# A change to a kernel

A Trainium2 kernel in raw Bass. Each change is traced through the code before it is run; then its result is given, and at the end why.

## The inputs

The reference program's inputs, by name, type and shape:

~~~text
x: float32 [8, 128, 128]
ctx_1024: float32 [8, 128, 128]
mask_BxS2_bk0: bool [8, 128]
g_xattn: float32 [4]
g_ffn: float32 [4]
L0_xattn_Wq: float32 [128, 128]
L0_xattn_bq: float32 [128]
L0_xattn_Wk: float32 [128, 128]
L0_xattn_bk: float32 [128]
L0_xattn_Wv: float32 [128, 128]
L0_xattn_bv: float32 [128]
L0_xattn_Wo: float32 [128, 128]
L0_xattn_bo: float32 [128]
L0_ffn_router_weight: float32 [16, 128]
L0_ffn_e_bias: float32 [16]
L0_ffn_gate_w: float32 [16, 64, 128]
L0_ffn_up_w: float32 [16, 64, 128]
L0_ffn_down_w: float32 [16, 128, 64]
L0_ffn_sh_gate_w: float32 [128, 128]
L0_ffn_sh_up_w: float32 [128, 128]
L0_ffn_sh_down_w: float32 [128, 128]
L1_xattn_Wq: float32 [128, 128]
L1_xattn_bq: float32 [128]
L1_xattn_Wk: float32 [128, 128]
L1_xattn_bk: float32 [128]
L1_xattn_Wv: float32 [128, 128]
L1_xattn_bv: float32 [128]
L1_xattn_Wg: float32 [128, 128]
L1_xattn_bg: float32 [128]
L1_xattn_Wo: float32 [128, 128]
L1_xattn_bo: float32 [128]
L1_ffn_W_fc: float32 [512, 128]
L1_ffn_b_fc: float32 [512]
L1_ffn_A_fc: float32 [16, 128]
L1_ffn_B_fc: float32 [512, 16]
L1_ffn_W_proj: float32 [128, 512]
L1_ffn_b_proj: float32 [128]
L1_ffn_A_proj: float32 [16, 512]
L1_ffn_B_proj: float32 [128, 16]
L2_xattn_ln_m_w: float32 [128]
L2_xattn_ln_m_b: float32 [128]
L2_xattn_ln_l_w: float32 [128]
L2_xattn_ln_l_b: float32 [128]
L2_xattn_Wq: float32 [128, 512]
L2_xattn_Wkv: float32 [128, 1024]
L2_xattn_Wout: float32 [512, 128]
L2_ffn_gate_w: float32 [8, 128]
L2_ffn_w1: float32 [8, 128, 128]
L2_ffn_b1: float32 [8, 128]
L2_ffn_w2: float32 [8, 128, 128]
L2_ffn_b2: float32 [8, 128]
L2_ffn_w3: float32 [8, 128, 128]
L2_ffn_b3: float32 [8, 128]
L2_ffn_sw1: float32 [256, 128]
L2_ffn_sw2: float32 [256, 128]
L2_ffn_sw3: float32 [128, 256]
L3_xattn_in_proj_weight: float32 [384, 128]
L3_xattn_in_proj_bias: float32 [384]
L3_xattn_out_w: float32 [128, 128]
L3_xattn_out_b: float32 [128]
L3_ffn_gate_w: float32 [64, 128]
L3_ffn_gate_bias: float32 [64]
L3_ffn_eg_w: float32 [64, 64, 128]
L3_ffn_eu_w: float32 [64, 64, 128]
L3_ffn_ed_w: float32 [64, 128, 64]
L3_ffn_sg_w: float32 [128, 128]
L3_ffn_su_w: float32 [128, 128]
L3_ffn_sd_w: float32 [128, 128]
~~~

## The kernel

This version passes the check below. Parts that the changes do not touch are left out, as marked.

~~~python
import math
import concourse.bass as bass
from concourse import mybir
from contextlib import ExitStack
def flamingo_kernel(nc, a, out):
    f32, f32r, bf16 = mybir.dt.float32, mybir.dt.float32r, mybir.dt.bfloat16
    ACT, ALU, X = mybir.ActivationFunctionType, mybir.AluOpType, mybir.AxisListType.X
    ds = bass.ds
    P, T, B = 128, 1024, 8
    HALF = T // 2
    BH = B // 2
    HEADS, HD = 16, 8
# ... lines 13 to 17 left out
    with ctx:
# ... lines 19 to 25 left out
        latents = sb("latents", [P, B, 2, P])
        ident = sb("ident", [P, P])
# ... lines 28 to 55 left out
        v1 = arena[:, 3072:4096].rearrange("p (b d) -> p b d", b=B)
        k2 = arena[:, 0:8192].rearrange("p (m b k) -> p m b k", m=4, b=B)
        q2 = arena[:, 8192:12288].rearrange("p (m t) -> p m t", m=4)
        v2 = arena[:, 12288:20480].rearrange("p (t s d) -> p t s d", t=2 * B, d=64)
# ... lines 60 to 65 left out
        v_ones = sb("v_ones", [P, B, 512])
# ... lines 67 to 97 left out
        bank = [ctx.enter_context(nc.psum_tensor(f"bank{n}", [P, 512], f32)) for n in range(8)]
# ... lines 99 to 125 left out
        NORMS = []
        NORM_OF = {}
        for s in range(8):
            NORM_OF[s] = [len(NORMS)]
# ... lines 130 to 137 left out
        a_k, a_k_rows, a_q, a_q_rows = (signal(n) for n in ("a_k", "a_k_rows", "a_q", "a_q_rows"))
# ... lines 139 to 149 left out
        UNITS = B * QUADS
# ... lines 151 to 158 left out
        m_logit, m_score, m_comb, m_combT, m_combE = (
            signal(n) for n in ("m_logit", "m_score", "m_comb", "m_comb_t", "m_comb_evac"))
# ... lines 161 to 221 left out
        def over_batches(engine, batch):
            batch(0, 0)
            batch(1, 1)
            with engine.Fori(1, B // 2 - 1) as pair:
                batch(2 * pair, 0)
                batch(2 * pair + 1, 1)
            batch(B - 2, 0)
            batch(B - 1, 1)
# ... lines 230 to 235 left out
        def _(sp):
# ... lines 237 to 239 left out
            load(ident[:, :], a["ident"], in_ident)
# ... lines 241 to 285 left out
        def _(pool):
# ... lines 287 to 297 left out
            spread_columns(2, ident[:, :])
# ... lines 299 to 327 left out
                        if not (last and k == 7):
                            hidden_rest(k, v + k, True)
                        if k in (1, 2):
                            rest(k + 1, q + k + 1)
                        if k in (5, 6) and not last:
                            rest(k - 5, q + k - 1)
                over_rounds(pool, m, round_)
            quantised = [0]
            def step(ins):
                quantised[0] += 1
                ins.then_inc(d_step, 1)
                pool.wait_ge(d_step, quantised[0])
            def fake_quantise(n, k):
                w = ffn_weights(n)
                s1, i1_, n1 = w_scale[:, n:n + 1], w_inv[:, n:n + 1], w_neg[:, n:n + 1]
                q, e = diag[:, 0, :], diag[:, 1, :]
                if k == 0:
                    if n == 0:
                        pool.wait_ge(d_scaled, 1)
                    step(nc.gpsimd.tensor_scalar(q, w, i1_, None, ALU.mult))
                if k == 1:
                    step(nc.gpsimd.tensor_scalar(e, q, n1, None, ALU.mult))
                if k == 2:
                    step(nc.gpsimd.tensor_tensor(e, e, w, ALU.add))
                if k == 3:
                    step(nc.gpsimd.tensor_scalar(e, e, i1_, None, ALU.mult))
                if k == 4:
                    step(nc.gpsimd.tensor_tensor(q, e, q, ALU.add))
                if k == 5:
                    step(nc.gpsimd.tensor_scalar(q, q, ROUND, ROUND, ALU.add, ALU.subtract))
                if k == 6:
                    step(nc.gpsimd.tensor_scalar(q, q, 127.0, -128.0, ALU.min, ALU.max))
                if k == 7:
                    step(nc.gpsimd.tensor_scalar(e, q, s1, None, ALU.mult))
                if k == 8:
                    step(nc.gpsimd.tensor_tensor(e, e, w, ALU.subtract))
                if k == 9:
                    step(nc.gpsimd.tensor_tensor(w, w, e, ALU.add))
            def attn(before):
                with pool.Fori(0, B) as b:
                    pool.wait_ge(update_ready, before + b + 1)
                    xs = x[:, :, :].rearrange("p c t -> p (c t)")
                    dst = xs[:, ds(b * P, P)]
                    nc.gpsimd.tensor_tensor(dst, dst, upd[:, 0:P], ALU.add).then_inc(x_updated, 1)
            pool.wait_ge(d_rowmax, 2)
            nc.gpsimd.partition_all_reduce(w_max[:, 2:4], w_max[:, 0:2], P, REDUCE_MAX).then_inc(d_max, 1)
            for b in range(B):
                pool.wait_ge(update_ready, b + 1)
                dst = x[:, b // BH, b % BH * P:b % BH * P + P]
                nc.gpsimd.tensor_tensor(dst, dst, upd[:, 0:P], ALU.add).then_inc(x_updated, 1)
                for k in range(3 * b, min(3 * b + 3, QUANTISED)):
                    fake_quantise(k // 10, k % 10)
            pool.wait_ge(in_mats3, 16)
            pool.wait_ge(a_q, 8)
            spread_columns(0, mats3[:, 0:P])
            spread_columns(1, mats3[:, P:2 * P])
            moe(MOE[0])
            for c in range(2):
                pool.wait_ge(xc_mul, c + 1)
                nc.gpsimd.tensor_scalar(latent_half(0)(c), ctx_cen[:, c, :].rearrange("p (b t) -> p b t", b=BH),
                                        col(LNMW), col(LNMB), ALU.mult, ALU.add).then_inc(xc_out, 1)
            with pool.Fori(0, B) as b:
                pool.wait_ge(update_ready, u_count(4) + b + 1)
                xs = x[:, :, :].rearrange("p c t -> p (c t)")
                dst = xs[:, ds(b * P, P)]
                nc.gpsimd.tensor_tensor(dst, dst, upd[:, 0:P], ALU.add).then_inc(x_updated, 1)
            for e in range(8):
                for c in range(2):
                    pool.wait_ge(e_v, 2 * e + c + 1)
                    if e == 0:
                        pool.wait_ge(e_z, 2)
                    if e > 0:
                        pool.wait_ge(e_y, 2 * (e - 1) + c + 1)
                    nc.gpsimd.tensor_tensor(cen[:, c, :], cen[:, c, :], wc[:, c, :], ALU.add)\
                        .then_inc(e_y, 1)
            attn(u_count(6))
            moe(MOE[1])
        @block.tensor
        def _(pe):
            mm = nc.tensor.matmul
# ... lines 408 to 413 stand in the diff
                    pe.wait_ge(x_updated, x_count(s - 1, c))
                if kind == "x" and s == 0:
                    pe.wait_ge(in_x, 16)
                if i > 0:
                    pe.wait_ge(ln_out, 2 * (i - 1) + c + 1)
                mm(bank[c][:, :], centre[:, :], src(c), start=True, stop=True).then_inc(ln_centred, 1)
            def norm_var(i, c):
                pe.wait_ge(ln_sq, 2 * i + c + 1)
                for j in range(BH):
                    last = mm(bank[2 + c][:, j:j + 1], sq[:, c, j * P:j * P + P], mean_w[:, :],
                              start=True, stop=True)
                last.then_inc(ln_var, 1)
            def norm_spread(i, c):
                pe.wait_ge(ln_inv, 2 * i + c + 1)
                for j in range(BH):
                    last = nc.tensor.transpose(bank[2 + c][:, j * P:j * P + P],
                                               rstd[:, c, j:j + 1].to_broadcast([P, P]), ident[:, :])
                last.then_inc(ln_spread, 1)
            def norm_means(i):
                for c in range(2):
                    norm_stats(i, c)
            def norm_rest(i):
                for c in range(2):
# ... lines 437 to 444 stand in the diff
                    last = mm(bank[7][:, 8 * m_:8 * m_ + 8], wide_w[2][:, m_ * P:m_ * P + P], cols[:, 0:8],
                              start=True, stop=True)
                last.then_inc(a_bias, 1)
            def k_rows_of(inst, n, to):
                c, m_ = n // 4, n % 4
                masked = inst == 0
                ins = mm(to[:, :], spread_w[:, 0, m_ * P:m_ * P + P], context[:, c, :], start=True,
                         stop=not masked)
                if masked:
                    ins = mm(to[:, :], mask_at[:, :], mask_neg[:, c * HALF:c * HALF + HALF], start=False, stop=True)
                ins.then_inc(a_k, 1)
            def q_rows_of(inst, c):
                if c == 0:
                    pe.wait_ge(a_q_rows, 8 * inst)
                for m_ in range(4):
                    if c == 1:
                        pe.wait_ge(a_q_rows, 8 * inst + m_ + 1)
                    mm(bank[4 + m_][:, :], spread_w[:, 1, m_ * P:m_ * P + P], xn[:, c, :],
                       start=True, stop=True).then_inc(a_q, 1)
            def attn_v(inst, c, to):
                for j in range(BH):
                    last = mm(to[:, j * P:j * P + P], context[:, c, j * P:j * P + P],
                              A_MATS[inst][:, 2 * P:3 * P], start=True, stop=True)
                last.then_inc(a_vproj, 1)
            def attn(inst):
                base, tb, yb = UNITS * inst, B * inst, B * inst
                w = A_MATS[inst]
                def scores(b, p):
                    if b == 0 and p == 0:
                        pe.wait_ge(a_q_rows, 8 * inst + 4)
                        pe.wait_ge(a_k_rows, 8 * inst + 8)
                    if b == B // 2 and p == 0:
                        pe.wait_ge(a_q_rows, 8 * inst + 8)
                    if b > 0:
                        pe.wait_ge(a_sub, base + 4 * b + 2 * p - 2)
                    for m_ in range(QUADS):
                        for i in range(2):
                            r = 2 * p + i
                            rows = slice(32 * r, 32 * r + 32)
                            ins = mm(bank[r][:, m_ * P:m_ * P + P], q_rows[rows, m_, b * P:b * P + P],
                                     k_rows[rows, m_, b * P:b * P + P], start=True, stop=True)
                            if m_ == QUADS - 1:
                                ins.then_inc(a_s, 1)
                def transposes(b, u):
                    n = 4 * b + u
                    pe.wait_ge(a_exp, base + n + 1)
                    if n >= 2:
                        pe.wait_ge(a_ev, base + n - 1)
                    for m_ in range(QUADS):
                        last = nc.tensor.transpose(bank[4 + u % 2][:, m_ * P:m_ * P + P],
                                                   wb[:, u % 2, m_ * P:m_ * P + P], ident[:, :])
                    last.then_inc(a_tr, 1)
                def probs_v(b, u):
                    pe.wait_ge(a_ev, base + 4 * b + u + 1)
                    g, e = u // 2, u % 2
                    if u == 0:
                        if b == 0:
                            pe.wait_ge(a_vtok, 2 * inst + 2)
                        else:
                            pe.wait_ge(a_ocopy, tb + b)
                    for m_ in range(QUADS):
                        h = 8 * g + 2 * m_ + e
                        last = mm(bank[6][32 * m_:32 * m_ + 32, g * P:g * P + P],
                                  v_ones[:, b, 32 * h:32 * h + 32], wc[:, e, m_ * P:m_ * P + P],
                                  start=(e == 0), stop=(e == 1))
                    last.then_inc(a_pv, 1)
                def tail(b, u):
                    if u == 1:
                        pe.wait_ge(a_ocopy, tb + b + 1)
                        if b > 0:
                            pe.wait_ge(update_ready, u_count(A_STAGE[inst]) + b)
                        for g in range(2):
                            last = nc.tensor.transpose(bank[7][:, g * P:g * P + P], o_sb[:, g, :], ident[:, :])
                        last.then_inc(a_turned, 1)
                    if u == 2:
                        pe.wait_ge(a_norm, tb + b + 1)
                        nc.tensor.transpose(bank[7][:, 2 * P:3 * P], o_tok[:, :], ident[:, :]).then_inc(a_back, 1)
                    if u == 3:
                        pe.wait_ge(a_ofm, yb + b + 1)
                        mm(bank[7][:, 3 * P:4 * P], w[:, 3 * P:4 * P], o_fm[:, 0, :], start=True, stop=True)\
                            .then_inc(a_y, 1)
# ... lines 526 to 531 stand in the diff
                        if u % 2 == 1 and b + 1 < B:
                            scores(b + 1, u // 2)
                        transposes(b, u)
                        if u > 0:
                            probs_v(b, u - 1)
                        elif b > 0:
                            probs_v(b - 1, 3)
# ... lines 539 to 546 stand in the diff
                    .then_inc(o_bias, 1)
            def moe(m):
                n, u0, q0 = m["n"], m["u0"], m["q0"]
                for c in range(2):
                    pe.wait_ge(ln_out, 2 * NORM_OF[m["stage"]][0] + c + 1)
                    for j in range(BH):
                        last = mm(bank[4 + c][:, j * P:j * P + P], xn[:, c, j * P:j * P + P],
                                  m["mats"][:, m["at"]:m["at"] + P], start=True, stop=True)
                    last.then_inc(m_logit, 1)
                def product(out, w, w_rest, x_, x_rest, start=True, stop=True):
                    mm(out, w, x_, start=start, stop=False)
                    mm(out, w, x_rest, start=False, stop=False)
                    return mm(out, w_rest, x_, start=False, stop=stop)
                def gate_up(slot, c, k, unit, pair):
                    pe.wait_ge(m_w_lo, pair + 1)
                    if not isinstance(unit, int) or unit >= u0 + 4:
                        pe.wait_ge(m_t, unit - 2 * n - 3)
                    elif unit >= u0 + 2:
                        pe.wait_ge(m_h, unit - 1)
                    for col_, bank_, done in ((0, bank[k % 2], m_g), (P, bank[2 + k % 2], m_u)):
                        product(bank_[:, :], w_hi[:, slot, col_:col_ + P], w_lo[:, slot, col_:col_ + P],
                                xn_hi[:, c, :], xn_lo[:, c, :]).then_inc(done, 1)
                def weight(slot, c, k, unit):
                    if not isinstance(unit, int) or unit >= u0 + 4:
                        pe.wait_ge(m_h, unit - 1)
                    mm(bank[4 + k % 2][:, :], w_hi[:, slot, 384:512], comb_t[:, c * HALF:c * HALF + HALF],
                       start=True, stop=True).then_inc(m_cb, 1)
                def down(slot, c, k, unit, start=False, stop=False):
                    pe.wait_ge(m_h_lo, unit + 1)
                    product(bank[6 + c][:, :], w_hi[:, slot, 256:384], w_lo[:, slot, 256:384],
                            h_hi[:, k % 2, :], h_lo[:, k % 2, :], start, stop).then_inc(m_down, 1)
                def combine_t(c):
                    pe.wait_ge(m_comb, 4 * n + 2)
                    for j in range(BH):
                        last = nc.tensor.transpose(bank[4 + c][:, j * P:j * P + P],
                                                   comb_pieces[:, BH * c + j, :], ident[:, :])
                    last.then_inc(m_combT, 1)
                def round_(i, first, last):
                    v = u0 + 2 + 8 * i
                    for k, (slot, c) in enumerate(ORDER):
                        if not (first and k < 4):
                            gate_up(slot, c, k, v + k, q0 + 1 + 4 * i + slot)
                        weight(slot, c, k, v + k)
                        if k >= 2:
                            down(*ORDER[k - 2], k, v + k - 2, stop=last and k == 7)
                        elif not first:
                            down(*ORDER[k + 6], k, v + k - 2)
# ... lines 594 to 603 stand in the diff
                    combine_t(c)
                pe.wait_ge(m_combE, 4 * n + 2)
                over_rounds(pe, m, round_)
                for k in (6, 7):
                    down(*ORDER[k], k, u0 + m["units"] - 8 + k, stop=(k == 7))
            pe.wait_ge(prepared, 1)
            keep_busy(11, bank[7])
            pe.wait_ge(prepared, 5)
            norm_means(0)
            for c in range(2):
                norm_var(0, c)
            pe.wait_ge(in_ctx, 48)
            pe.wait_ge(w_spread, 2)
            pe.wait_ge(pool_ready, 4)
            bias_spread()
            for c in range(2):
                norm_spread(0, c)
            pe.wait_ge(w_spread, 4)
            pe.wait_ge(a_mask, 1)
            def k0(n):
                if n >= 3:
                    pe.wait_ge(a_k_rows, n - 2)
                k_rows_of(0, n, bank[4 + n % 3])
            for n in range(4):
                k0(n)
            bias_through_o(0)
            pe.wait_ge(w_spread, 6)
            pe.wait_ge(a_k_rows, 4)
            pe.wait_ge(ln_out, 1)
            pe.wait_ge(tgb_ready, 3)
            q_rows_of(0, 0)
            pe.wait_ge(a_q_rows, 3)
            for n in range(4, 8):
                k0(n)
            for c in range(2):
                pe.wait_ge(a_k_rows, 7 + c)
                attn_v(0, c, bank[4 + c])
# ... lines 641 to 647 stand in the diff
            norm(NORM_OF[2][0])
            pe.wait_ge(x_updated, x_count(1, 1))
            for c in range(2):
                mm(bank[6 + c][:, :], w[:, P:2 * P], context[:, c, :], start=True, stop=True)\
                    .then_inc(b_proj, 1)
            for c in range(2):
                pe.wait_ge(ln_out, 2 * NORM_OF[2][0] + c + 1)
                mm(bank[2 + c][:, :], w[:, 0:P], xn[:, c, :], start=True, stop=True).then_inc(b_proj, 1)
            for c in range(2):
                pe.wait_ge(b_evac, 3 + c)
                for j in range(BH):
                    last = mm(bank[c][:, j * P:j * P + P], q1[:, c, j * P:j * P + P],
                              k1[:, c, j * P:j * P + P], start=True, stop=True)
                last.then_inc(b_s, 1)
            for c in range(2):
                for j in range(BH):
                    last = mm(bank[4 + c][:, j * P:j * P + P], context[:, c, j * P:j * P + P],
                              w[:, 2 * P:3 * P], start=True, stop=True)
                last.then_inc(b_v, 1)
            for c in range(2):
                mm(bank[6 + c][:, :], w[:, 3 * P:4 * P], xn[:, c, :], start=True, stop=True)\
                    .then_inc(b_proj, 1)
            pe.wait_ge(b_p, 1)
            mm(bank[0][:, :], lora[:, 0:P], lora[:, P:5 * P], start=True, stop=True).then_inc(d_lora, 1)
            pe.wait_ge(b_p, 2)
            for j in range(4):
                last = mm(bank[1][:, j * P:j * P + P], lora[:, 5 * P + j * P:5 * P + j * P + P],
                          lora[:, 9 * P:10 * P], start=True, stop=True)
            last.then_inc(d_lora, 1)
            for c in range(2):
                mm(bank[2 + c][:, :], centre[:, :], context[:, c, :], start=True, stop=True).then_inc(xc_centred, 1)
            for c in range(2):
                pe.wait_ge(b_vev, c + 1)
                pe.wait_ge(b_n, c + 1)
                for j in range(BH):
                    last = nc.tensor.transpose(bank[4 + c][:, j * P:j * P + P],
                                               wb[:, c, j * P:j * P + P], ident[:, :])
                last.then_inc(b_tr, 1)
            for c in range(2):
                pe.wait_ge(b_evac, 5 + c)
                pe.wait_ge(b_pt, c + 1)
                for j in range(BH):
                    last = mm(bank[6 + c][:, j * P:j * P + P], v1[:, BH * c + j, :],
                              wc[:, c, j * P:j * P + P], start=True, stop=True)
                last.then_inc(b_pv, 1)
            pe.wait_ge(d_w, 2)
            for c in range(2):
                pe.wait_ge(b_ctx, c + 1)
                mm(bank[c][:, :], w[:, 4 * P:5 * P], wa[:, c, :], start=True, stop=True)\
                    .then_inc(b_y, 1)
            for c in range(2):
                pe.wait_ge(xc_sq, c + 1)
                for j in range(BH):
                    last = mm(bank[4 + c][:, j:j + 1], ctx_sq[:, c, j * P:j * P + P], mean_w[:, :],
                              start=True, stop=True)
                last.then_inc(xc_var, 1)
            norm_means(NORM_OF[3][0])
            pe.wait_ge(xc_cen, 2)
            norm_rest(NORM_OF[3][0])
            for c in range(2):
                pe.wait_ge(xc_inv, c + 1)
                for j in range(BH):
                    last = nc.tensor.transpose(bank[4 + c][:, j * P:j * P + P],
                                               rstd_ctx[:, c, j:j + 1].to_broadcast([P, P]), ident[:, :])
                last.then_inc(xc_spread, 1)
            for c in range(2):
                pe.wait_ge(ln_out, 2 * NORM_OF[3][0] + c + 1)
            def up(m_):
                f, c = m_ // 2, m_ % 2
                if m_ >= 4:
                    pe.wait_ge(d_act, m_ - 3)
                elif m_ >= 2:
                    pe.wait_ge(xc_mul, m_ - 1)
                mm(bank[2 + m_ % 4][:, :], mats1[:, (5 + f) * P:(6 + f) * P], xn[:, c, :],
                   start=True, stop=True).then_inc(d_up, 1)
            up(0)
            up(1)
            for m_ in range(8):
                f, c = m_ // 2, m_ % 2
                if m_ + 2 < 8:
# ... lines 728 to 734 left out
            i4 = NORM_OF[4][0]
            norm(i4)
# ... lines 737 to 776 left out
            def transposes2(b, u):
# ... lines 778 to 781 left out
                for k in range(4):
                    last = nc.tensor.transpose(bank[4 + u % 2][:, k * P:k * P + P],
                                               wb[:, u % 2, k * P:k * P + P], ident[:, :])
# ... lines 785 to 807 left out
            for b in range(B):
# ... lines 809 to 811 left out
                if b + 1 < B:
# ... lines 813 to 818 left out
                if b + 1 < B:
                    scores2(b + 1, 1)
                transposes2(b, 3)
            probs_v2(B - 1, 1)
            through_o2(B - 1)
            w = mats2
            pe.wait_ge(w_spread, 10)
            pe.wait_ge(l_ofm, B)
# ... lines 827 to 833 left out
            norm_means(NORM_OF[5][0])
            for c in range(2):
                norm_var(NORM_OF[5][0], c)
            k1_rows(2)
            k1_rows(3)
            for c in range(2):
                norm_spread(NORM_OF[5][0], c)
            for c in range(2):
                pe.wait_ge(ln_out, 2 * NORM_OF[5][0] + c + 1)
                for j in range(BH):
                    last = mm(bank[4 + c][:, j * P:j * P + P], xn[:, c, j * P:j * P + P],
                              w[:, 16 * P:17 * P], start=True, stop=True)
                last.then_inc(m_logit, 1)
            for n in range(4, 8):
                k1_rows(n)
            def shared_down(k):
                f, c = k // 2, k % 2
                pe.wait_ge(e_sh, k + 1)
                if k < 2:
                    pe.wait_ge(a_k_rows, 15 + k)
                mm(bank[6 + c][:, :], w[:, (21 + f) * P:(22 + f) * P], wc[:, c, :],
                   start=(f == 0), stop=(f == 1)).then_inc(e_zd, 1)
            def combine_t2(c):
                pe.wait_ge(m_comb, 2 + c + 1)
                for j in range(BH):
                    last = nc.tensor.transpose(
                        bank[4 + c][:, :].bitcast(bf16)[:, j * P:j * P + P],
                        comb_pieces2[:, BH * c + j, :], ident_bf[:, :])
                last.then_inc(m_combT, 1)
            for f in range(2):
                for c in range(2):
                    k = 2 * f + c
                    if k >= 2:
                        pe.wait_ge(e_sh, k - 1)
                    mm(bank[c][:, :], w[:, (17 + f) * P:(18 + f) * P], xn[:, c, :],
                       start=True, stop=True).then_inc(e_h1, 1)
                    mm(bank[2 + c][:, :], w[:, (19 + f) * P:(20 + f) * P], xn[:, c, :],
                       start=True, stop=True).then_inc(e_x3, 1)
                    if k == 3:
                        combine_t2(0)
                    if k >= 1:
                        shared_down(k - 1)
            shared_down(3)
            def late(e, c):
                pe.wait_ge(e_h, 2 * e + c + 1)
                if (e, c) != (0, 0):
                    pe.wait_ge(e_v, 2 * e + c)
                mm(bank[6][:, :], ring[:, e % 4, 2 * P:3 * P], wb[:, c, :], start=True, stop=True)\
                    .then_inc(e_x2, 1)
            def weight(k):
                e, c = k // 2, k % 2
                if k < 2:
                    pe.wait_ge(m_combE, 3 + k)
                if k >= 1:
                    pe.wait_ge(e_xs, k)
                mm(bank[4][:, :], select2[:, e, 0, :], comb_t2[:, c * HALF:c * HALF + HALF],
                   start=True, stop=True).then_inc(e_wb, 1)
            weight(0)
            for k in range(16):
                e, c = k // 2, k % 2
                if 1 <= k < 15:
                    weight(k + 1)
                pe.wait_ge(w_in[e % 4], fills2(e))
                pe.wait_ge(e_xs, k + 1)
                if k >= 2:
                    pe.wait_ge(e_h, k - 1)
                    pe.wait_ge(e_x3b, k - 1)
                mm(bank[c][:, :], ring[:, e % 4, 0:P], wa[:, c, :], start=True, stop=True)\
                    .then_inc(e_h1, 1)
                mm(bank[2 + c][:, :], ring[:, e % 4, P:2 * P], wa[:, c, :], start=True, stop=True)\
                    .then_inc(e_x3, 1)
                if k == 0:
                    combine_t2(1)
                    weight(1)
                if k >= 1:
                    late((k - 1) // 2, (k - 1) % 2)
                    pe.wait_ge(e_u, k)
                mm(bank[5][:, :], select2[:, e, 1, :], comb_t2[:, c * HALF:c * HALF + HALF],
                   start=True, stop=True).then_inc(e_mk, 1)
            late(7, 1)
            i6 = NORM_OF[6][0]
            pe.wait_ge(e_v, 16)
            pe.wait_ge(e_z, 2)
# ... lines 917 to 930 stand in the diff
            fn = nc.scalar.activation
            def norm_means(i):
                if i != NORM_OF[3][0]:
                    nc.scalar.preload_act_table(ACT.Sqrt)
                for c in range(2):
                    act.wait_ge(ln_centred, 2 * i + c + 1)
                    fn(sq[:, c, :], bank[c][:, :], ACT.Square).then_inc(ln_sq, 1)
            def norm_rest(i):
                for c in range(2):
                    act.wait_ge(ln_var, 2 * i + c + 1)
                    twice = i == NORM_OF[4][0]
                    fn(rstd[:, c, :], bank[2 + c][:, 0:BH], ACT.Sqrt, bias=(eps2_col if twice else eps_col)[:, :],
                       scale=1.0 + EPS if twice else 1.0).then_inc(ln_std, 1)
            def norm(i):
                norm_means(i)
                norm_rest(i)
            def k_rows_out(inst, n, src):
                c, m_ = n // 4, n % 4
                act.wait_ge(a_k, 8 * inst + n + 1)
                fn(k_rows[:, m_, c * HALF:c * HALF + HALF], src[:, :], ACT.Identity,
                   bias=bias_rows[:, m_, 4 * inst:4 * inst + 1]).then_inc(a_k_rows, 1)
            def q_rows_out(inst, c):
                for m_ in range(4):
                    act.wait_ge(a_q, 8 * inst + 4 * c + m_ + 1)
                    fn(q_rows[:, m_, c * HALF:c * HALF + HALF], bank[4 + m_][:, :], ACT.Identity,
                       bias=bias_rows[:, m_, 4 * inst + 1:4 * inst + 2]).then_inc(a_q_rows, 1)
            def v_token_major(inst, c, src):
                act.wait_ge(a_vproj, 2 * inst + c + 1)
                fn(v_wide[:, 32 * c:32 * c + 32, 0:4:3, 0:HD],
                   src[:, :].rearrange("p (n e d) -> p n e d", e=2, d=HD), ACT.Copy).then_inc(a_vtok, 1)
            def update(s, src, n, width):
                if n is not None:
                    act.wait_ge(x_updated, n)
                if s in (0, 2, 3, 6):
                    fn(upd[:, 0:width], src, ACT.Identity, bias=tgb[:, s:s + 1], scale=tg[:, s:s + 1])\
                        .then_inc(update_ready, 1)
                else:
                    fn(upd[:, 0:width], src, ACT.Copy, scale=tg[:, s:s + 1]).then_inc(update_ready, 1)
            def units(base, s, before, scale, y_before, turned):
                back, y = bank[7][:, 2 * P:3 * P], bank[7][:, 3 * P:4 * P]
                def exp(b, u):
                    act.wait_ge(a_sub, base + 4 * b + u + 1)
                    if base > 0 or beyond(b, 1) or u > 1:
                        act.wait_ge(a_tr, base + 4 * b + u - 1)
                    fn(wb[:, u % 2, :], wa[:, u % 2, :], ACT.Exp, scale=scale).then_inc(a_exp, 1)
                def evac(b, u):
                    act.wait_ge(a_tr, base + 4 * b + u + 1)
                    if base > 0 or beyond(b, 1) or u > 1:
                        act.wait_ge(a_pv, base + 4 * b + u - 1)
                    fn(wc[:, u % 2, :], bank[4 + u % 2][:, :], ACT.Copy).then_inc(a_ev, 1)
                def copy_o(b):
                    act.wait_ge(a_pv, base + 4 * b + 4)
                    if turned > 0 or beyond(b, 1):
                        act.wait_ge(a_turned, turned + b)
                    fn(o_sb[:, 0:2, :], bank[6][:, 0:2 * P], ACT.Copy).then_inc(a_ocopy, 1)
                def copy_back(b):
                    act.wait_ge(a_back, y_before + b + 1)
                    if y_before > 0 or beyond(b, 1):
                        act.wait_ge(a_y, y_before + b)
                    fn(o_fm[:, 0, :], back, ACT.Copy).then_inc(a_ofm, 1)
                def batch_update(b):
                    act.wait_ge(a_y, y_before + b + 1)
                    update(s, y, before + b if before > 0 or beyond(b, 1) else None, P)
                def batch(b, odd):
                    for u in range(4):
                        if u < 3:
                            exp(b, u + 1)
                        elif not (isinstance(b, int) and b == B - 1):
                            exp(b + 1, 0)
                        if u == 0 and beyond(b, 2):
                            batch_update(b - 2)
                        if u == 3 and beyond(b, 1):
                            copy_back(b - 1)
                        evac(b, u)
                        if u == 0 and beyond(b, 1):
                            copy_o(b - 1)
                exp(0, 0)
                over_batches(act, batch)
                batch_update(B - 2)
                copy_o(B - 1)
                copy_back(B - 1)
                batch_update(B - 1)
            def attn2():
# ... lines 1014 to 1038 left out
                for n in range(4 * B):
                    b, u = n // 4, n % 4
                    if n + 1 < 4 * B:
# ... lines 1042 to 1047 left out
                copy_o2(B - 1)
                update2(B - 1)
            def moe(m):
# ... lines 1051 to 1056 left out
                def scores(c):
                    act.wait_ge(m_logit, 4 * n + c + 1)
                    fn(routing(0, 2 * BH, m["E"])[:, BH * c:BH * c + BH, :],
                       bank[4 + c][:, :].rearrange("p (t e) -> p t e", t=4)[:, :, 0:m["E"]],
                       ACT.Sigmoid).then_inc(m_score, 1)
# ... lines 1062 to 1081 left out
                for c in range(2):
                    act.wait_ge(ln_out, 2 * NORM_OF[s][0] + c + 1)
# ... lines 1084 to 1128 left out
            norm(NORM_OF[1][0])
            moe(MOE[0])
            norm(NORM_OF[2][0])
# ... lines 1132 to 1158 left out
            norm(NORM_OF[3][0])
# ... lines 1160 to 1168 left out
            norm(NORM_OF[4][0])
# ... lines 1170 to 1177 left out
            norm(NORM_OF[5][0])
# ... lines 1179 to 1181 left out
            for c in range(2):
                act.wait_ge(m_shift, c + 1)
                fn(rt[:, c, 0:32], rt[:, c, 0:32], ACT.Exp).then_inc(m_score, 1)
# ... lines 1185 to 1214 left out
            norm(NORM_OF[6][0])
# ... lines 1216 to 1219 left out
            units(UNITS, 6, 24, SCALE_A, B, B)
            norm(NORM_OF[7][0])
            moe(MOE[1])
        @block.vector
        def _(dve):
# ... lines 1225 to 1242 left out
            def norm_rest(i):
                _, dst, affine, _ = NORMS[i]
# ... lines 1245 to 1258 left out
            def norm(i):
                norm_means(i)
                norm_rest(i)
# ... lines 1262 to 1280 left out
            def attn(inst):
                base, tb, yb = UNITS * inst, B * inst, B * inst
# ... lines 1283 to 1298 left out
                divide(B - 1)
            def attn2():
# ... lines 1301 to 1317 left out
                for n in range(4 * B):
                    normalise(n)
                    if n + 2 < 4 * B:
# ... lines 1321 to 1355 left out
            def route_groups(m):
                n, E, G = m["n"], m["E"], m["G"]
                for c in range(2):
                    dve.wait_ge(m_score, 4 * n + c + 1)
# ... lines 1360 to 1468 left out
            v.tensor_scalar(centre[:, :], ident[:, :], 1.0 / P, None, ALU.subtract).then_inc(prepared, 1)
            v.tensor_reduce(mask_col[:, :], ident[:, :].rearrange("p (r x) -> p r x", r=4)[:, :, HD], X, ALU.add)\
# ... lines 1471 to 1496 left out
            norm(NORM_OF[1][0])
            dve.wait_ge(in_consts, 64)
            moe(MOE[0])
            norm(NORM_OF[2][0])
# ... lines 1501 to 1533 left out
            norm(NORM_OF[3][0])
# ... lines 1535 to 1539 left out
            norm(NORM_OF[4][0])
# ... lines 1541 to 1546 left out
            norm(NORM_OF[5][0])
# ... lines 1548 to 1554 left out
            def pick(c):
                dve.wait_ge(m_score, 2 + c + 1)
# ... lines 1557 to 1606 left out
            norm(NORM_OF[6][0])
# ... lines 1608 to 1611 left out
            norm(NORM_OF[7][0])
            moe(MOE[1])
def kernel(**inputs):
# ... lines 1615 to 1619 left out
    I = {name: _np.asarray(value) for name, value in inputs.items()}
    P, T, D, HEADS, HD = 128, 1024, 128, 16, 8
# ... lines 1622 to 1690 left out
def _constants(np, ml):
    P = 128
# ... lines 1693 to 1701 left out
    return {
        "ident": np.eye(P, dtype=np.float32),
# ... lines 1704 to 1707 left out
~~~

## The check

Each version is built for the chip and then run in the instruction-level simulator with its race detector on. The run must end, and the outputs must be finite and agree with the reference within bounds. A version can fail by a data race, a semaphore race, a deadlock, NaN or inf, wrong values, a read of memory that it has not written, or a refusal by the build. The simulator fills memory that was never written with NaN and refuses most reads of bytes that still belong to an earlier tile. The race detector takes semaphore waits and drains, with what follows from them, as order. Queue order serves between TensorE's matmuls and transposes, except in the row-tile case below; on another engine it does not order a compute instruction's write after an earlier compute instruction's read, whatever the distance. It also counts as data races, when nothing orders them, two engines on one PSUM bank and 32-partition quadrant, reads included; two matmuls from different row tiles of one tiling mode into one bank and quadrant; and two Pool instructions in which different Q7 cores both read or both write the same 16 partitions, the cores being counted from each operand's start partition. A wait on an engine's compute instruction covers its earlier compute instructions. Most reads of SBUF or PSUM bytes last written under another tensor's name are refused, padding included.

## Change 1, to the kernel above

~~~diff
--- before.py
+++ after.py
@@ -408,6 +408,9 @@
             def keep_busy(n, to):
                 for _ in range(n):
                     mm(to[:, 0:P], idle_w, idle_w, start=True, stop=True)
+            def keep_warm(n, to):
+                for _ in range(n):
+                    mm(to[:, 0:P], ident[:, :], ident[:, :], start=True, stop=True)
             def norm_stats(i, c):
                 src, dst, affine, (kind, s) = NORMS[i]
                 if kind == "x" and s > 0:
@@ -437,8 +440,9 @@
                     norm_var(i, c)
                 for c in range(2):
                     norm_spread(i, c)
-            def norm(i):
+            def norm(i, idle=0):
                 norm_means(i)
+                keep_warm(idle, bank[4])
                 norm_rest(i)
             def bias_spread():
                 for m_ in range(QUADS):
@@ -526,6 +530,8 @@
                 scores(0, 0)
                 scores(0, 1)
                 q_rows_of(inst, 1)
+                pe.wait_ge(a_q_rows, 8 * inst + 5)
+                keep_warm(5, bank[4])
                 pe.wait_ge(a_q_rows, 8 * inst + 8)
                 for b in range(B):
                     for u in range(4):
@@ -539,8 +545,13 @@
                         if b > 0:
                             tail(b - 1, u)
                 probs_v(B - 1, 3)
-                for u in range(4):
-                    tail(B - 1, u)
+                keep_warm(2, bank[3])
+                tail(B - 1, 1)
+                keep_warm(3, bank[3])
+                tail(B - 1, 2)
+                keep_warm(2, bank[3])
+                tail(B - 1, 3)
+                keep_warm(2, bank[3])
             def bias_through_o(inst):
                 vb = A_BIAS[inst][2]
                 mm(bank[7][:, 64:65], A_MATS[inst][:, 3 * P:4 * P], col(vb), start=True, stop=True)\
@@ -594,10 +605,13 @@
                 for c in range(2):
                     pe.wait_ge(m_x_lo[c], n + 1)
                     gate_up(3, c, c, u0 + c, q0)
+                pe.wait_ge(m_score, 4 * n + 2)
+                keep_warm(5 + 6 * n, bank[5])
                 for k in range(2):
                     gate_up(*ORDER[k], k, u0 + 2 + k, q0 + 1 + ORDER[k][0])
                 for c in range(2):
                     down(3, c, c, u0 + c, start=True)
+                keep_warm(3 + 4 * n, bank[5])
                 for k in range(2, 4):
                     gate_up(*ORDER[k], k, u0 + 2 + k, q0 + 1 + ORDER[k][0])
                 for c in range(2):
@@ -641,7 +655,7 @@
             pe.wait_ge(a_vtok, 2)
             pe.wait_ge(ln_out, 2)
             attn(0)
-            norm(NORM_OF[1][0])
+            norm(NORM_OF[1][0], 2)
             moe(MOE[0])
             w = mats1
             pe.wait_ge(in_mats1, 32)
@@ -917,14 +931,15 @@
             bias_through_o(1)
             attn_v(1, 0, bank[4])
             attn_v(1, 1, bank[5])
-            norm(i6)
             pe.wait_ge(a_vtok, 4)
+            norm(i6, 3)
+            keep_warm(4, bank[5])
             pe.wait_ge(tgb_ready, 4)
             pe.wait_ge(ln_out, 2 * i6 + 1)
             q_rows_of(1, 0)
             pe.wait_ge(ln_out, 2 * i6 + 2)
             attn(1)
-            norm(NORM_OF[7][0])
+            norm(NORM_OF[7][0], 2)
             moe(MOE[1])
         @block.scalar
         def _(act):
~~~

### Trace

1. The diff, hunk by hunk.
- `keep_warm(n, to)`: n matmuls of `ident` by `ident` into columns 0:128 of a given bank, start and stop set, no increment.
- `norm(i, idle=0)`: `keep_warm(idle, bank[4])` between `norm_means` and `norm_rest`.
- `attn`, head: a wait on `a_q_rows >= 8*inst+5`, then five matmuls into bank 4.
- `attn`, end: the `for u in range(4)` loop of tails becomes `tail(B-1, 1..3)` with 2, 3, 2 and 2 matmuls into bank 3 around them.
- `moe`: a wait on `m_score >= 4*n+2`, then 5+6n matmuls into bank 5; 3+4n more after the first two `down` calls.
- Calls: `norm(NORM_OF[1][0], 2)`, `norm(i6, 3)`, `norm(NORM_OF[7][0], 2)`.
- The `a_vtok >= 4` wait moves ahead of the norm for i6, and four matmuls into bank 5 follow that norm.

2. Operand of `keep_warm`. `ident` is [128,128], loaded once under `in_ident`. Before the first `keep_warm`, PE has run `norm_spread(0, c)`, which uses `ident[:, :]` as a transpose operand, after waiting on `prepared >= 5`; `prepared` is raised by DVE instructions that themselves read `ident`, such as the `tensor_scalar` producing `centre`. No printed line rewrites it. Output is 128 fp32 columns, 512 bytes, inside one bank; PE reads SBUF and writes PSUM, both legal. Both operands share one dtype.

3. Bank bits. The Trainium skill's PSUM page states that a first matmul clears the written-bits of the whole bank. Could that break an open group? The accumulating groups in `attn` and `moe` are `down` in banks 6 and 7, `probs_v` in bank 6, and `product` in banks 0 to 3, closed inside one call. Bank 3 is touched only in the attention tail, when no `product` group is open; banks 4 and 5 carry single matmuls or transposes at those points. No partial sum is lost.

4. Head of `attn`, bank 4. `q_rows_of(inst, 1)` writes bank 4 with m_=0, raising `a_q` to 8*inst+5. ACT reads it in `q_rows_out(inst, 1)`, m_=0, with `act.wait_ge(a_q, 8*inst+4+0+1)`, and that instruction raises `a_q_rows` to 8*inst+5 (5 for inst 0, 13 for inst 1). PE waits for exactly that value. ACT's remaining reads, m_=1 to 3, touch banks 5 to 7. The next writer of bank 4 is `transposes(0, 0)`, also PE, full array rows. Can the wait hang? All four c=1 matmuls are already issued, so it needs nothing later from PE. Older V readers of bank 4 are behind `a_vtok` 2 or 4.

5. End of `attn`, bank 3. Last score write: `scores(7, 1)`, rows 96 to 127, bank 3. `scores` itself guards reuse with `a_sub, base+4*b+2*p-2`; for b=1, p=1 that is base+4, all units of batch 0, so `a_sub` marks the last read of the bank by the softmax. Before the first `keep_warm(2, bank[3])`, PE runs `probs_v(7, 3)`, which waits `a_ev >= base+32`. ACT raises it in `evac(7, 3)`, after `exp(7, 3)` waited `a_sub >= base+32`. The chain PE, `a_ev`, ACT, `a_sub` covers the last score reads, and the scores they read as well, so the change from 32-row tiles to the full array is ordered too. Base is 0 or 32 with `UNITS` = 8*4; the numbers agree.

6. Tails. `tail(b, 0)` has no matching branch, so dropping u=0 drops nothing. Tails 1, 2 and 3 still run in order with their waits, among them `a_ocopy` tb+8, `a_norm` tb+8, `a_ofm` yb+8. During them ACT and DVE work on banks 6 and 7, not 3. Bank 3 is next written by `norm_var(i, 1)`, on PE, before any other engine reads it.

7. `norm(.., 2)` for stages 1 and 7, bank 4. The last evacuation of bank 4 is `evac(7, 2)`, `a_ev` base+31; PE has waited for base+32. During the norm ACT reads banks 0 and 1 (`bank[c]`), then 2 and 3. Bank 4 is next written by the logits, on PE. No conflict.

8. `moe`, bank 5. Logits of c=1 go to bank 5; the printed reader is ACT's `scores(c)`, which waits `m_logit >= 4*n+c+1` and raises `m_score`. For n=0 the value waited is 2. Does n=1 get 6? The middle expert stage adds two more `m_score` increments, the `ACT.Exp` loop read by `pick` at 3 and 4, so MOE[1] gives 5 and 6: 4*1+2 = 6. Consistent with `dve.wait_ge(m_score, 4*n+c+1)`.

9. Could that wait hang? Scores need only the logits, already issued with `m_logit`; PE has also issued `gate_up(3, 0)` and `(3, 1)`. A hang would need ACT to place `scores` behind unit u0+2. The order of the ACT calls is left out; the routing chain starts from scores, so nothing printed supports that order.

10. The second MoE burst, 3 (n=0) or 7 (n=1) matmuls into bank 5, comes before `combine_t(1)`, whose transposes write bank 5. Between the scores read and `m_combT` no printed instruction of another engine touches bank 5; evacuation follows `m_combT`. Closed by PE queue order.

11. Around i6. `attn_v(1, 0, bank[4])` and `attn_v(1, 1, bank[5])` are read by `v_token_major`, which raises `a_vtok` to 3 and 4. The moved wait therefore covers both banks before `keep_warm(3, bank[4])` in the norm and `keep_warm(4, bank[5])` after it. `q_rows_of(1, 0)` then rewrites banks 4 to 7 on PE. No race.

12. Does the moved wait close a cycle? PE now waits for `a_vtok` 4 before `norm_means(i6)`. If ACT ran `v_token_major(1, ..)` after its own `norm(NORM_OF[6][0])`, ACT would wait on `ln_centred` from PE, and PE on `a_vtok`: a deadlock. If ACT runs it before, there is none. Those lines, 1185 to 1214 and 1216 to 1219, are left out. PE issues `attn_v(1, ..)` before its norm, which suggests the evacuation fills the same gap on ACT, but no printed line decides it. `v_token_major` itself waits only for `a_vproj`, which PE raises before the moved wait.

13. Weighing. All new writes are to banks whose previous readers are covered: bank 4 by `a_q_rows` 8*inst+5, `a_ev` and `a_vtok`; bank 3 by `a_ev` through `a_sub`; bank 5 by `m_score` and `a_vtok`. No counts change, since `keep_warm` increments nothing. The riskiest new access is the bank 5 burst in `moe`, closed by `pe.wait_ge(m_score, 4 * n + 2)`. The remaining doubt is the hang of step 12, which rests on unseen ACT lines. The forecast is a pass.

Verdict before the run: it passes the check (chance of passing: 82 in 100).

### Result

The version passed the check. It also gave the right result on a Trainium2 chip.

## Why change 1 passed

A near version failed with a data race:

~~~text
PsumBankConflict: PSUM bank conflict (core 0): PE WRITE(bank5) and the earlier Activation READ(bank5) both use PSUM bank 5, partitions 0-31, and nothing orders them: the earlier instruction is Activation instruction #121 and engine PE is only synchronized with Activation instructions through #120.
Prior Instruction I-3995 : ACT Activation wait:S[m_logit]>=2 out=[dt.float32@arena_set+16448:[[20480, 128], [1, 64]]] in=[dt.float32@bank5_set:[[512, 128], [128, 4], [1, 16]], 0, 1, 0] func=ActivationFunctionType.Sigmoid  update:S[m_score]++1
[cut]
~~~

From that version to this one:

~~~diff
--- before.py
+++ after.py
@@ -606,4 +606,5 @@
                     pe.wait_ge(m_x_lo[c], n + 1)
                     gate_up(3, c, c, u0 + c, q0)
+                pe.wait_ge(m_score, 4 * n + 2)
                 keep_warm(5 + 6 * n, bank[5])
                 for k in range(2):
~~~

The riskiest addition is the burst `keep_warm(5 + 6 * n, bank[5])` in `moe`. Before it, PE writes the second half's logits into `bank[4 + c]` with c=1, which is bank 5, and raises `m_logit`. ACT's `scores(c)` then reads that bank with a Sigmoid and raises `m_score`. The `gate_up(3, c, c, u0 + c, q0)` calls in between wait on `m_x_lo`, `m_w_lo` and nothing that shows the second Sigmoid finished.

The line that keeps it right is `pe.wait_ge(m_score, 4 * n + 2)`: 2 for n=0, and 6 for n=1, since the expert stage between raises `m_score` twice more in the `ACT.Exp` loop that `pick` waits for.

The near version lacks only that line. Its message names a PE write to bank 5 against an ACT read of bank 5, the Sigmoid that waits `m_logit`>=2 and raises `m_score`; PE was synchronized through Activation instruction #120 and the read is #121. The PE instruction is not named; it is likely the first matmul of this burst. The deciding rule, that two engines on one bank and quadrant need an order, stands in the check and the message, and the Trainium skill's PSUM page says the hardware raises a collision error there.

The trace in hindsight. The forecast was right, and step 8 decided it: the second Sigmoid is the last printed reader of bank 5, and the wait covers it. Its count holds: 4*0+2 = 2 and 4*1+2 = 6.

Steps 9 and 12 rested on left-out ACT lines: whether the Sigmoids, or `v_token_major` for the second attention, come late enough to close a cycle. Step 10 rested on "no printed instruction of another engine". The pass settles both hang doubts in the simulator; the run on the chip also gave the right result. Recounts in steps 4 and 5 agree: 8*inst+5 is 5 and 13, and the last unit of a batch loop of 8 by 4 is base+32.

To carry over. When filler matmuls are added to a PSUM bank, find the last ACT or DVE read of that bank and check that PE's waits before the first filler, with what follows from them, cover that read, with the count recomputed for each repeat of the stage.
